# A change to a kernel

A Trainium2 kernel in raw Bass. Each change is traced through the code before it is run; then its result is given, and at the end why.

## The inputs

The reference program's inputs, by name, type and shape:

~~~text
dense_ctx: float32 [1024, 16]
ids: int32 [1024, 32]
tbl_0: float32 [1250, 64]
tbl_1: float32 [125000, 64]
tbl_2: float32 [12500, 64]
tbl_3: float32 [12500, 64]
tbl_4: float32 [1250, 64]
tbl_5: float32 [1000, 64]
tbl_6: float32 [1000, 64]
tbl_7: float32 [125000, 64]
tbl_8: float32 [1000, 64]
tbl_9: float32 [125000, 64]
tbl_10: float32 [12500, 64]
tbl_11: float32 [1250, 64]
tbl_12: float32 [1250, 64]
tbl_13: float32 [1250, 64]
tbl_14: float32 [1000, 64]
tbl_15: float32 [12500, 64]
tbl_16: float32 [1000, 64]
tbl_17: float32 [1250, 64]
tbl_18: float32 [1250, 64]
tbl_19: float32 [1250, 64]
tbl_20: float32 [1000, 64]
tbl_21: float32 [1250, 64]
tbl_22: float32 [1000, 64]
tbl_23: float32 [1000, 64]
tbl_24: float32 [12500, 64]
tbl_25: float32 [1000, 64]
tbl_26: float32 [1250, 64]
tbl_27: float32 [12500, 64]
tbl_28: float32 [1000, 64]
tbl_29: float32 [1250, 64]
tbl_30: float32 [1000, 64]
tbl_31: float32 [1000, 64]
W_top1: float32 [272, 512]
b_top1: float32 [512]
W_top2: float32 [512, 256]
b_top2: float32 [256]
W_top3: float32 [256, 1]
L0_rec_kernel: float32 [64, 496, 64]
L0_rec_W: float32 [256, 496]
L0_rec_b: float32 [256]
~~~

## The kernel

This version passes the check below.

~~~python
import numpy as np
import concourse.bass as bass
from concourse import mybir
from contextlib import ExitStack
F32 = mybir.dt.float32
F32R = mybir.dt.float32r
I32 = mybir.dt.int32
ALU = mybir.AluOpType
ACT = mybir.ActivationFunctionType
FIELDS, DIM, BATCH, DENSE = 32, 64, 1024, 16
P = 128
ROWS = 512
PASSES = BATCH // ROWS
BT = ROWS // P
BLOCKS = FIELDS // 2
NBLOCKS = PASSES * BLOCKS
UNITS = BLOCKS * BLOCKS
STEPS = UNITS // 2
NSTEPS = PASSES * STEPS
QUADS = STEPS // 2
NQUADS = PASSES * QUADS
CHUNK = 16
CHUNKS = UNITS // CHUNK
QUAD_UNITS = 4
KSLOTS = 8
BUFS = 3
AHEAD = 2
K_AHEAD = 3
XSLOTS = 6
Q_UNITS = 64
QUARTERS = UNITS // Q_UNITS
C_OUT, H1, H2 = 256, 512, 256
PAIR_ROWS = QUARTERS * P
def pass_units():
    units = []
    for n in range(BLOCKS):
        if n % 2:
            units += [(2 * n - 1, n - 1), (2 * n + 1, n)]
        for m in range(n):
            units += [(2 * n + 1, m), (2 * n, m)]
    return units
PASS_UNITS = pass_units()
def unit_pairs(unit):
    j, m = unit
    return [(i, j) if i < j else None for i in (2 * m, 2 * m + 1)]
def pij_row(w, half):
    q, v = w // Q_UNITS, w % Q_UNITS
    return P * q + 32 * (v % 4) + 2 * (v // 4) + half
def quad_block(k):
    units = PASS_UNITS[QUAD_UNITS * (k % QUADS):QUAD_UNITS * (k % QUADS + 1)]
    return k // QUADS * BLOCKS + max(j // 2 for j, _ in units)
def block_places():
    first, last = {}, {}
    for k in range(NQUADS):
        for j, _ in PASS_UNITS[QUAD_UNITS * (k % QUADS):QUAD_UNITS * (k % QUADS + 1)]:
            b = k // QUADS * BLOCKS + j // 2
            first.setdefault(b, k)
            last[b] = k
    places = {1: 0}
    for b in range(AHEAD, NBLOCKS):
        places[b] = places[b - 1] + 3
        if b < BLOCKS:
            places[b] = min(places[b], first[b - 1] + 1)
        if b >= XSLOTS:
            places[b] = max(places[b], last[b - XSLOTS] + 1)
        assert places[b] <= first[b]
    return {b: places[b] for b in range(AHEAD, NBLOCKS)}
BLOCK_PLACES = block_places()
assert len(set(BLOCK_PLACES.values())) == len(BLOCK_PLACES)
BLOCK_AT = {k: b for b, k in BLOCK_PLACES.items()}
STARTUP = [("k", 0), ("k", 1), ("x", 0), ("x", 1), ("k", 2)]
CHUNK_AT = {CHUNK // QUAD_UNITS * (c - K_AHEAD): c for c in range(K_AHEAD, CHUNKS)}
def build(nc, dense_t, ids, tables, w_pair, b_pair, w1, b1, w2, b2, w3, kraw, ident_in, sel_in, out):
    k_scratch = nc.dram_tensor("k_split", (CHUNKS, 2, 2, DIM, 1024), F32, kind="Internal").ap()
    ctx = ExitStack()
    with ctx:
        def sb(name, shape, dt=F32):
            return ctx.enter_context(nc.sbuf_tensor(name, shape, dt))
        def sem(name):
            return ctx.enter_context(nc.semaphore(name))
        xt = sb("xt", [P, NBLOCKS * ROWS])
        xr = sb("xr", [P, XSLOTS, 2, 2, ROWS], F32R)
        gathered = [sb(f"gathered{i}", [P, BT, P]) for i in range(2)]
        xsplit = [sb(f"xsplit{i}", [P, 2, ROWS], F32R) for i in range(2)]
        kslot = [sb(f"kslot{i}", [P, QUAD_UNITS, P], F32R) for i in range(KSLOTS)]
        ksplit = [sb(f"ksplit{i}", [P, 2, 1024]) for i in range(2)]
        prod = sb("prod", [P, 4, 2, ROWS])
        pij_sb = [sb(f"pij{p}", [P, QUARTERS, ROWS]) for p in range(PASSES)]
        w_eff = sb("w_eff", [P, QUARTERS, H1])
        b_eff = sb("b_eff", [P, H1 // P])
        b1_sb = sb("b1_sb", [P, H1 // P])
        bp_sb = sb("bp_sb", [P, C_OUT // P])
        ident = sb("ident", [P, P])
        sel = sb("sel", [P, 62])
        idx = sb("idx", [P, BATCH // P, FIELDS], I32)
        def part_of(start, rows, cols):
            return xt[0:rows, start:start + cols], start + cols
        second = BLOCKS * ROWS
        wp_sb, at = part_of(second, P, 2 * PAIR_ROWS)
        w1_sb, at = part_of(at, P, 2 * H1)
        wp_sb = wp_sb.rearrange("p (c n) -> p c n", c=2)
        w1_sb = w1_sb.rearrange("p (c n) -> p c n", c=2)
        assert at <= second + 4 * ROWS
        w1d_sb, at = part_of(0, DENSE, H1)
        w2_sb, at = part_of(at, P, 4 * H2)
        w2_sb = w2_sb.rearrange("p (c n) -> p c n", c=4)
        w3_sb, at = part_of(at, P, 2)
        b2_sb, at = part_of(at, P, 2)
        dense_sb, at = part_of(at, DENSE, BATCH)
        assert at <= second
        TOWER_LOADS = 5
        h1_sb = [xt[:, second + 4 * p * ROWS:second + 4 * (p + 1) * ROWS].rearrange("p (c n) -> p c n", c=4)
                 for p in range(PASSES)]
        h2_sb = [xt[:, second + (8 + 2 * p) * ROWS:second + (10 + 2 * p) * ROWS].rearrange("p (c n) -> p c n", c=2)
                 for p in range(PASSES)]
        y_sb = ksplit[0][0:1, 0, 0:BATCH]
        t_ps = ctx.enter_context(nc.psum_tensor("t_ps", [P, BUFS, 2, ROWS], F32))
        acc = ctx.enter_context(nc.psum_tensor("acc", [P, ROWS], F32))
        tp = ctx.enter_context(nc.psum_tensor("tp", [P, ROWS], F32))
        banks = [t_ps[:, i // 2, i % 2, :] for i in range(2 * BUFS)]
        consts_in = sem("consts_in")
        idx_in = sem("idx_in")
        w_in = sem("w_in")
        block_in = [sem(f"block_in{i}") for i in range(2)]
        transposed = sem("transposed")
        x_hi_done = sem("x_hi_done")
        x_lo_done = sem("x_lo_done")
        x_ready = sem("x_ready")
        kraw_in = [sem(f"kraw_in{i}") for i in range(2)]
        k_hi_done = sem("k_hi_done")
        k_lo_done = sem("k_lo_done")
        k_stored = [sem(f"k_stored{i}") for i in range(2)]
        kslot_in = [sem(f"kslot_in{i}") for i in range(KSLOTS)]
        t_ready = sem("t_ready")
        prod_ready = sem("prod_ready")
        summed = sem("summed")
        pij_ready = sem("pij_ready")
        w_eff_mm = sem("w_eff_mm")
        w_eff_done = sem("w_eff_done")
        tower_in = sem("tower_in")
        mm_done = sem("mm_done")
        act_done = sem("act_done")
        out_done = sem("out_done")
        block = ctx.enter_context(nc.Block())
        @block.sync
        def _(sp):
            def load_raw(c):
                sp.dma_start(ksplit[c % 2][:, 1, :], kraw[c, :, :]).then_inc(kraw_in[c % 2], 16)
            def store_split(c):
                sp.wait_ge(k_lo_done, c + 1)
                for a in range(2):
                    sp.dma_start(k_scratch[c, a, :, :, :].rearrange("s d x -> d s x"),
                                 ksplit[c % 2][64 * a:64 * a + 64, :, :]).then_inc(k_stored[c % 2], 16)
            def load_next_raw(c):
                sp.wait_ge(k_stored[c % 2], 32 * (c // 2 + 1))
                if c + 2 < CHUNKS:
                    load_raw(c + 2)
            def load_slot(k):
                c, v = k % QUADS * QUAD_UNITS // CHUNK, k * QUAD_UNITS % CHUNK
                src = k_scratch[c, v // 8, :, :, P * (v % 8):P * (v % 8 + QUAD_UNITS)]
                sp.dma_start(kslot[k % KSLOTS][:].rearrange("p u n -> p (u n)").bitcast(F32),
                             src.rearrange("s d x -> (s d) x")).then_inc(kslot_in[k % KSLOTS], 16)
            sp.dma_start(idx[:], ids.rearrange("(t p) f -> p t f", p=P)).then_inc(idx_in, 16)
            load_raw(0)
            load_raw(1)
            sp.dma_start(ident[:], ident_in).then_inc(consts_in, 16)
            sp.dma_start(sel[:], sel_in).then_inc(consts_in, 16)
            for dst, src in ((wp_sb, w_pair.rearrange("(c p) n -> p c n", p=P)),
                             (w1_sb, w1[0:C_OUT, :].rearrange("(c p) n -> p c n", p=P)),
                             (bp_sb[:], b_pair), (b1_sb[:], b1)):
                sp.dma_start(dst, src).then_inc(w_in, 16)
            for c in range(K_AHEAD):
                store_split(c)
                load_next_raw(c)
                if c < 2:
                    for k in range(CHUNK // QUAD_UNITS * c, CHUNK // QUAD_UNITS * (c + 1)):
                        load_slot(k)
            for k in range(NQUADS):
                if k in CHUNK_AT:
                    store_split(CHUNK_AT[k])
                if k - 2 in CHUNK_AT:
                    load_next_raw(CHUNK_AT[k - 2])
                if k + KSLOTS < NQUADS:
                    sp.wait_ge(t_ready, 2 * k + 2)
                    load_slot(k + KSLOTS)
                if k == QUADS + 4:
                    sp.wait_ge(prod_ready, STEPS)
                    for dst, src in ((w1d_sb, w1[C_OUT:C_OUT + DENSE, :]),
                                     (w2_sb, w2.rearrange("(c p) n -> p c n", p=P)),
                                     (w3_sb, w3), (b2_sb, b2), (dense_sb, dense_t)):
                        sp.dma_start(dst, src).then_inc(tower_in, 16)
            sp.wait_ge(act_done, PASSES * (4 + 2 + 1))
            sp.dma_start(out, y_sb).then_inc(out_done, 16)
            sp.wait_ge(out_done, 16)
        @block.gpsimd
        def _(pool):
            pool.wait_ge(idx_in, 16)
            for b in range(NBLOCKS):
                p, n = b // BLOCKS, b % BLOCKS
                if b >= 2:
                    pool.wait_ge(transposed, b - 1)
                for t in range(BT):
                    for half in range(2):
                        f = 2 * n + half
                        pool.indirect_dma_start(
                            out=gathered[b % 2][:, t, DIM * half:DIM * (half + 1)], out_offset=None,
                            in_=tables[f],
                            in_offset=bass.IndirectOffsetOnAxis(ap=idx[:, p * BT + t, f:f + 1], axis=0),
                        ).then_inc(block_in[b % 2], 16)
        @block.tensor
        def _(pe):
            def transpose_block(b):
                pe.wait_ge(block_in[b % 2], P * (b // 2 + 1))
                if b:
                    pe.wait_ge(x_hi_done, b)
                for t in range(BT):
                    mm = pe.transpose(tp[:, t * P:(t + 1) * P], gathered[b % 2][:, t, :], ident[:])
                mm.then_inc(transposed, 1)
            def fold_weights():
                pe.wait_ge(w_in, 64)
                for m in range(QUARTERS):
                    for c in range(2):
                        pe.matmul(banks[m], wp_sb[:, c, P * m:P * (m + 1)], w1_sb[:, c, :],
                                  start=(c == 0), stop=(c == 1))
                for m in range(H1 // P):
                    for c in range(2):
                        mm = pe.matmul(banks[4][:, m:m + 1], w1_sb[:, c, P * m:P * (m + 1)], bp_sb[:, c:c + 1],
                                       start=(c == 0), stop=(c == 1))
                mm.then_inc(w_eff_mm, 1)
            block_seen = [-1]
            def products(k):
                pe.wait_ge(kslot_in[k % KSLOTS], 16 * (k // KSLOTS + 1))
                for s in (2 * k, 2 * k + 1):
                    if s % 2 or s < 2 * BUFS:
                        if s >= BUFS:
                            pe.wait_ge(prod_ready, s - BUFS + 1)
                    for h in range(2):
                        w = 2 * s + h
                        j, m = PASS_UNITS[w % UNITS]
                        b = w // UNITS * BLOCKS + j // 2
                        if b > block_seen[0] or (quad_block(k) == b and j % 2 == 0):
                            pe.wait_ge(x_ready, 2 * b + (1 if j % 2 else 2))
                            block_seen[0] = max(b, block_seen[0])
                        for part in range(2):
                            mm = pe.matmul(t_ps[:, s % BUFS, h, :], kslot[k % KSLOTS][:, w % QUAD_UNITS, :],
                                           xr[:, b % XSLOTS, j % 2, part, :], start=(part == 0), stop=(part == 1))
                    mm.then_inc(t_ready, 1)
            def sum_over_e(k):
                c = k % (Q_UNITS // QUAD_UNITS)
                if k and c == 0:
                    pe.wait_ge(pij_ready, k * QUAD_UNITS // Q_UNITS)
                pe.wait_ge(prod_ready, 2 * k + 2)
                for g in range(QUAD_UNITS):
                    mm = pe.matmul(acc[32 * g:32 * g + 32, :], sel[:, 30 - 2 * c:62 - 2 * c],
                                   prod[:, 2 * (k % 2) + g // 2, g % 2, :],
                                   start=(c == 0), stop=(c == Q_UNITS // QUAD_UNITS - 1))
                mm.then_inc(summed, 1)
            pe.wait_ge(consts_in, 32)
            fold_weights()
            for b in range(AHEAD):
                transpose_block(b)
            pe.wait_ge(w_eff_done, 1)
            for k in range(NQUADS):
                if k in BLOCK_AT:
                    transpose_block(BLOCK_AT[k])
                products(k)
                if k:
                    sum_over_e(k - 1)
            sum_over_e(NQUADS - 1)
            count = [0]
            def layer_bank(rows, terms):
                n = count[0]
                count[0] += 1
                if n >= len(banks):
                    pe.wait_ge(act_done, n - len(banks) + 1)
                for k, (w, x) in enumerate(terms):
                    mm = pe.matmul(banks[n % len(banks)][0:rows, :], w, x, start=(k == 0), stop=(k == len(terms) - 1))
                mm.then_inc(mm_done, 1)
            pe.wait_ge(tower_in, 16 * TOWER_LOADS)
            for p in range(PASSES):
                pe.wait_ge(pij_ready, QUARTERS * (p + 1))
                for m in range(4):
                    layer_bank(P, [(w1d_sb[:, P * m:P * (m + 1)], dense_sb[:, p * ROWS:(p + 1) * ROWS])]
                               + [(w_eff[:, c, P * m:P * (m + 1)], pij_sb[p][:, c, :]) for c in range(QUARTERS)])
            for p in range(PASSES):
                pe.wait_ge(act_done, 4 * p + 4)
                for m in range(2):
                    layer_bank(P, [(w2_sb[:, c, P * m:P * (m + 1)], h1_sb[p][:, c, :]) for c in range(4)])
            for p in range(PASSES):
                pe.wait_ge(act_done, 8 + 2 * p + 2)
                layer_bank(1, [(w3_sb[:, c:c + 1], h2_sb[p][:, c, :]) for c in range(2)])
        @block.vector
        def _(dve):
            def split_k(c):
                dve.wait_ge(k_hi_done, c + 1)
                nc.vector.tensor_tensor(ksplit[c % 2][:, 1, :].bitcast(F32R), ksplit[c % 2][:, 1, :],
                                        ksplit[c % 2][:, 0, :], ALU.subtract).then_inc(k_lo_done, 1)
            def split_x(b):
                dve.wait_ge(x_hi_done, b + 1)
                nc.vector.tensor_tensor(xsplit[b % 2][:, 1, :], xt[:, b * ROWS:(b + 1) * ROWS],
                                        xsplit[b % 2][:, 0, :].bitcast(F32), ALU.subtract).then_inc(x_lo_done, 1)
            def multiply(s):
                first, m0 = s // STEPS * BLOCKS, PASS_UNITS[2 * s % UNITS][1]
                m1 = PASS_UNITS[2 * s % UNITS + 1][1]
                start = (first + m0) * ROWS
                if m0 == m1:
                    x = xt[:, start:start + ROWS].unsqueeze(1).to_broadcast([P, 2, ROWS])
                else:
                    x = xt[:, start:start + 2 * ROWS].rearrange("p (h n) -> p h n", h=2)
                dve.wait_ge(t_ready, s + 1)
                if s % 2 == 0 and s >= 4:
                    dve.wait_ge(summed, s // 2 - 1)
                nc.vector.tensor_tensor(prod[:, s % 4, :, :], t_ps[:, s % BUFS, :, :], x, ALU.mult)\
                  .then_inc(prod_ready, 1)
            for kind, n in STARTUP:
                split_x(n) if kind == "x" else split_k(n)
            for k in range(NQUADS):
                needed = k in BLOCK_AT and quad_block(k) == BLOCK_AT[k]
                if needed:
                    split_x(BLOCK_AT[k])
                multiply(2 * k)
                if k in BLOCK_AT and not needed:
                    split_x(BLOCK_AT[k])
                multiply(2 * k + 1)
                if k in CHUNK_AT:
                    split_k(CHUNK_AT[k])
        @block.scalar
        def _(act):
            def copy(dst, src):
                return nc.scalar.activation(dst, src, ACT.Copy)
            def round_k(c):
                act.wait_ge(kraw_in[c % 2], 16 * (c // 2 + 1))
                copy(ksplit[c % 2][:, 0, :].bitcast(F32R), ksplit[c % 2][:, 1, :]).then_inc(k_hi_done, 1)
            def prepare_x(b):
                act.wait_ge(transposed, b + 1)
                if b == BLOCKS:
                    act.wait_ge(w_eff_mm, 1)
                copy(xsplit[b % 2][:, 0, :], tp[:])
                copy(xt[:, b * ROWS:(b + 1) * ROWS], tp[:]).then_inc(x_hi_done, 1)
                act.wait_ge(x_lo_done, b + 1)
                for f in (1, 0):
                    for half in range(2):
                        last = copy(xr[64 * half:64 * half + 64, b % XSLOTS, f, :, :],
                                    xsplit[b % 2][64 * f:64 * f + 64, :, :].bitcast(F32))
                    last.then_inc(x_ready, 1)
            for kind, n in STARTUP:
                prepare_x(n) if kind == "x" else round_k(n)
                if (kind, n) == ("k", 1):
                    act.wait_ge(w_eff_mm, 1)
                    for m in range(QUARTERS):
                        copy(w_eff[:, m, :], banks[m])
                    for m in range(H1 // P):
                        last = nc.scalar.activation(b_eff[:, m:m + 1], banks[4][:, m:m + 1], ACT.Identity,
                                                    bias=b1_sb[:, m:m + 1])
                    last.then_inc(w_eff_done, 1)
            for k in range(NQUADS):
                if k in BLOCK_AT:
                    prepare_x(BLOCK_AT[k])
                if k in CHUNK_AT:
                    round_k(CHUNK_AT[k])
                if QUAD_UNITS * (k + 1) % Q_UNITS == 0:
                    q = QUAD_UNITS * k // Q_UNITS
                    act.wait_ge(summed, k + 1)
                    copy(pij_sb[q // QUARTERS][:, q % QUARTERS, :], acc[:]).then_inc(pij_ready, 1)
            count = [0]
            def finish(dst, rows, bias):
                n = count[0]
                count[0] += 1
                act.wait_ge(mm_done, n + 1)
                src = banks[n % len(banks)][0:rows, :]
                if bias is None:
                    copy(dst, src).then_inc(act_done, 1)
                else:
                    nc.scalar.activation(dst, src, ACT.Relu, bias=bias).then_inc(act_done, 1)
            act.wait_ge(w_eff_done, 1)
            act.wait_ge(tower_in, 16 * TOWER_LOADS)
            for p in range(PASSES):
                for m in range(4):
                    finish(h1_sb[p][:, m, :], P, b_eff[:, m:m + 1])
            for p in range(PASSES):
                for m in range(2):
                    finish(h2_sb[p][:, m, :], P, b2_sb[:, m:m + 1])
            for p in range(PASSES):
                finish(y_sb[:, p * ROWS:(p + 1) * ROWS], 1, None)
def lay_out(inputs):
    a = {k: np.asarray(v) for k, v in inputs.items()}
    rows, cols = np.triu_indices(FIELDS, k=1)
    number = {(int(i), int(j)): p for p, (i, j) in enumerate(zip(rows, cols))}
    k_in, w_in = a["L0_rec_kernel"], a["L0_rec_W"]
    kraw = np.zeros((CHUNKS, 2, DIM, CHUNK // 2, 2, DIM), k_in.dtype)
    w_pair = np.zeros((C_OUT, PAIR_ROWS), w_in.dtype)
    for w, unit in enumerate(PASS_UNITS):
        c, v = w // CHUNK, w % CHUNK
        for half, pair in enumerate(unit_pairs(unit)):
            if pair is not None:
                kraw[c, v // 8, :, v % 8, half, :] = k_in[:, number[pair], :]
                w_pair[:, pij_row(w, half)] = w_in[:, number[pair]]
    sel = np.zeros((P, 62), np.float32)
    sel[0:64, 30] = 1.0
    sel[64:128, 31] = 1.0
    def columns(x):
        return np.ascontiguousarray(x.reshape(-1, P).T)
    return {
        "dense_t": np.ascontiguousarray(a["dense_ctx"].T), "ids": a["ids"],
        **{f"tbl_{f}": a[f"tbl_{f}"] for f in range(FIELDS)},
        "w_pair": w_pair, "b_pair": columns(a["L0_rec_b"]),
        "w1": a["W_top1"], "b1": columns(a["b_top1"]), "w2": a["W_top2"], "b2": columns(a["b_top2"]),
        "w3": columns(a["W_top3"]), "kraw": kraw.reshape(CHUNKS, P, 1024),
        "ident": np.eye(P, dtype=np.float32), "sel": sel,
    }
def kernel(**inputs):
    import concourse.bacc as bacc
    from concourse.bass_utils import run_bass_kernel_spmd
    arrays = {f"{k}_dram": np.ascontiguousarray(v) for k, v in lay_out(inputs).items()}
    nc = bacc.Bacc("TRN2", target_bir_lowering=False, num_devices=1)
    d = {k[:-5]: nc.dram_tensor(k, v.shape, mybir.dt.from_np(v.dtype), kind="ExternalInput").ap()
         for k, v in arrays.items()}
    out = nc.dram_tensor("y_dram", (1, BATCH), F32, kind="ExternalOutput").ap()
    build(nc, d["dense_t"], d["ids"], [d[f"tbl_{f}"] for f in range(FIELDS)], d["w_pair"], d["b_pair"], d["w1"],
          d["b1"], d["w2"], d["b2"], d["w3"], d["kraw"], d["ident"], d["sel"], out)
    r = run_bass_kernel_spmd(nc, [arrays], core_ids=[0])
    return np.asarray(r.results[0]["y_dram"]).reshape(BATCH, 1)
~~~

## The check

Each version is built for the chip and then run in the instruction-level simulator with its race detector on. The run must end, and the outputs must be finite and agree with the reference within bounds. A version can fail by a data race, a semaphore race, a deadlock, NaN or inf, wrong values, a read of memory that it has not written, or a refusal by the build. The simulator fills memory that was never written with NaN and refuses most reads of bytes that still belong to an earlier tile.

## Change 1, to the kernel above

~~~diff
--- before.py
+++ after.py
@@ -27,6 +27,7 @@
 AHEAD = 2
 K_AHEAD = 3
 XSLOTS = 6
+EARLY = 8
 Q_UNITS = 64
 QUARTERS = UNITS // Q_UNITS
 C_OUT, H1, H2 = 256, 512, 256
@@ -60,7 +61,9 @@
     for b in range(AHEAD, NBLOCKS):
         places[b] = places[b - 1] + 3
         if b < BLOCKS:
-            places[b] = min(places[b], first[b - 1] + 1)
+            places[b] = min(places[b], max(b - 1, first[b] - 1))
+        if places[b] % (Q_UNITS // QUAD_UNITS) == Q_UNITS // QUAD_UNITS - 1:
+            places[b] -= 1
         if b >= XSLOTS:
             places[b] = max(places[b], last[b - XSLOTS] + 1)
         assert places[b] <= first[b]
@@ -68,7 +71,7 @@
 BLOCK_PLACES = block_places()
 assert len(set(BLOCK_PLACES.values())) == len(BLOCK_PLACES)
 BLOCK_AT = {k: b for b, k in BLOCK_PLACES.items()}
-STARTUP = [("k", 0), ("k", 1), ("x", 0), ("x", 1), ("k", 2)]
+STARTUP = [("k", 0), ("k", 1), ("x", 0), ("k", 2), ("x", 1)]
 CHUNK_AT = {CHUNK // QUAD_UNITS * (c - K_AHEAD): c for c in range(K_AHEAD, CHUNKS)}
 def build(nc, dense_t, ids, tables, w_pair, b_pair, w1, b1, w2, b2, w3, kraw, ident_in, sel_in, out):
     k_scratch = nc.dram_tensor("k_split", (CHUNKS, 2, 2, DIM, 1024), F32, kind="Internal").ap()
@@ -124,8 +127,11 @@
         block_in = [sem(f"block_in{i}") for i in range(2)]
         transposed = sem("transposed")
         x_hi_done = sem("x_hi_done")
+        xt_done = sem("xt_done")
         x_lo_done = sem("x_lo_done")
-        x_ready = sem("x_ready")
+        x_odd_ready = sem("x_odd_ready")
+        x_even_early = sem("x_even_early")
+        x_even_ready = sem("x_even_ready")
         kraw_in = [sem(f"kraw_in{i}") for i in range(2)]
         k_hi_done = sem("k_hi_done")
         k_lo_done = sem("k_lo_done")
@@ -212,22 +218,23 @@
             def transpose_block(b):
                 pe.wait_ge(block_in[b % 2], P * (b // 2 + 1))
                 if b:
-                    pe.wait_ge(x_hi_done, b)
+                    pe.wait_ge(xt_done, b)
+                    pe.wait_ge(x_lo_done, b)
                 for t in range(BT):
                     mm = pe.transpose(tp[:, t * P:(t + 1) * P], gathered[b % 2][:, t, :], ident[:])
                 mm.then_inc(transposed, 1)
-            def fold_weights():
-                pe.wait_ge(w_in, 64)
-                for m in range(QUARTERS):
+            def fold_weights(quarters):
+                for m in quarters:
                     for c in range(2):
                         pe.matmul(banks[m], wp_sb[:, c, P * m:P * (m + 1)], w1_sb[:, c, :],
                                   start=(c == 0), stop=(c == 1))
+            def fold_bias():
                 for m in range(H1 // P):
                     for c in range(2):
                         mm = pe.matmul(banks[4][:, m:m + 1], w1_sb[:, c, P * m:P * (m + 1)], bp_sb[:, c:c + 1],
                                        start=(c == 0), stop=(c == 1))
                 mm.then_inc(w_eff_mm, 1)
-            block_seen = [-1]
+            seen = {}
             def products(k):
                 pe.wait_ge(kslot_in[k % KSLOTS], 16 * (k // KSLOTS + 1))
                 for s in (2 * k, 2 * k + 1):
@@ -238,9 +245,14 @@
                         w = 2 * s + h
                         j, m = PASS_UNITS[w % UNITS]
                         b = w // UNITS * BLOCKS + j // 2
-                        if b > block_seen[0] or (quad_block(k) == b and j % 2 == 0):
-                            pe.wait_ge(x_ready, 2 * b + (1 if j % 2 else 2))
-                            block_seen[0] = max(b, block_seen[0])
+                        if b > seen.get(j % 2, -1):
+                            seen[j % 2] = b
+                            if j % 2:
+                                pe.wait_ge(x_odd_ready, b + 1)
+                            elif b < EARLY:
+                                pe.wait_ge(x_even_early, b + 1)
+                            else:
+                                pe.wait_ge(x_even_ready, b - EARLY + 1)
                         for part in range(2):
                             mm = pe.matmul(t_ps[:, s % BUFS, h, :], kslot[k % KSLOTS][:, w % QUAD_UNITS, :],
                                            xr[:, b % XSLOTS, j % 2, part, :], start=(part == 0), stop=(part == 1))
@@ -256,9 +268,12 @@
                                    start=(c == 0), stop=(c == Q_UNITS // QUAD_UNITS - 1))
                 mm.then_inc(summed, 1)
             pe.wait_ge(consts_in, 32)
-            fold_weights()
-            for b in range(AHEAD):
-                transpose_block(b)
+            pe.wait_ge(w_in, 64)
+            fold_weights(range(0, 3))
+            transpose_block(0)
+            fold_weights(range(3, QUARTERS))
+            fold_bias()
+            transpose_block(1)
             pe.wait_ge(w_eff_done, 1)
             for k in range(NQUADS):
                 if k in BLOCK_AT:
@@ -297,8 +312,14 @@
                                         ksplit[c % 2][:, 0, :], ALU.subtract).then_inc(k_lo_done, 1)
             def split_x(b):
                 dve.wait_ge(x_hi_done, b + 1)
-                nc.vector.tensor_tensor(xsplit[b % 2][:, 1, :], xt[:, b * ROWS:(b + 1) * ROWS],
-                                        xsplit[b % 2][:, 0, :].bitcast(F32), ALU.subtract).then_inc(x_lo_done, 1)
+                nc.vector.tensor_tensor(xsplit[b % 2][:, 1, :], tp[:], xsplit[b % 2][:, 0, :].bitcast(F32),
+                                        ALU.subtract).then_inc(x_lo_done, 1)
+                if b < EARLY:
+                    dve.wait_ge(x_lo_done, b + 1)
+                    for half in range(2):
+                        last = nc.vector.tensor_copy(xr[64 * half:64 * half + 64, b % XSLOTS, 0, :, :],
+                                                     xsplit[b % 2][0:64, :, :].bitcast(F32))
+                    last.then_inc(x_even_early, 1)
             def multiply(s):
                 first, m0 = s // STEPS * BLOCKS, PASS_UNITS[2 * s % UNITS][1]
                 m1 = PASS_UNITS[2 * s % UNITS + 1][1]
@@ -315,12 +336,12 @@
             for kind, n in STARTUP:
                 split_x(n) if kind == "x" else split_k(n)
             for k in range(NQUADS):
-                needed = k in BLOCK_AT and quad_block(k) == BLOCK_AT[k]
-                if needed:
-                    split_x(BLOCK_AT[k])
+                b = BLOCK_AT.get(k)
+                if b is not None and b < EARLY:
+                    split_x(b)
                 multiply(2 * k)
-                if k in BLOCK_AT and not needed:
-                    split_x(BLOCK_AT[k])
+                if b is not None and b >= EARLY:
+                    split_x(b)
                 multiply(2 * k + 1)
                 if k in CHUNK_AT:
                     split_k(CHUNK_AT[k])
@@ -335,17 +356,19 @@
                 act.wait_ge(transposed, b + 1)
                 if b == BLOCKS:
                     act.wait_ge(w_eff_mm, 1)
-                copy(xsplit[b % 2][:, 0, :], tp[:])
-                copy(xt[:, b * ROWS:(b + 1) * ROWS], tp[:]).then_inc(x_hi_done, 1)
+                if b - 2 in range(EARLY):
+                    act.wait_ge(x_even_early, b - 1)
+                copy(xsplit[b % 2][:, 0, :], tp[:]).then_inc(x_hi_done, 1)
+                copy(xt[:, b * ROWS:(b + 1) * ROWS], tp[:]).then_inc(xt_done, 1)
                 act.wait_ge(x_lo_done, b + 1)
-                for f in (1, 0):
+                for f in (1, 0) if b >= EARLY else (1,):
                     for half in range(2):
                         last = copy(xr[64 * half:64 * half + 64, b % XSLOTS, f, :, :],
                                     xsplit[b % 2][64 * f:64 * f + 64, :, :].bitcast(F32))
-                    last.then_inc(x_ready, 1)
+                    last.then_inc(x_odd_ready if f else x_even_ready, 1)
             for kind, n in STARTUP:
                 prepare_x(n) if kind == "x" else round_k(n)
-                if (kind, n) == ("k", 1):
+                if (kind, n) == ("x", 0):
                     act.wait_ge(w_eff_mm, 1)
                     for m in range(QUARTERS):
                         copy(w_eff[:, m, :], banks[m])
@@ -354,10 +377,10 @@
                                                     bias=b1_sb[:, m:m + 1])
                     last.then_inc(w_eff_done, 1)
             for k in range(NQUADS):
+                if k in CHUNK_AT:
+                    round_k(CHUNK_AT[k])
                 if k in BLOCK_AT:
                     prepare_x(BLOCK_AT[k])
-                if k in CHUNK_AT:
-                    round_k(CHUNK_AT[k])
                 if QUAD_UNITS * (k + 1) % Q_UNITS == 0:
                     q = QUAD_UNITS * k // Q_UNITS
                     act.wait_ge(summed, k + 1)
~~~

### Trace

1. The diff, hunk by hunk.
 - `EARLY = 8`; `block_places` gets a new cap and a shift off places that are 15 mod 16.
 - `STARTUP` puts `("k", 2)` before `("x", 1)`.
 - `x_ready` becomes `x_odd_ready`, `x_even_early`, `x_even_ready`; `xt_done` is new.
 - `transpose_block` waits on `xt_done` and `x_lo_done`; `fold_weights` is split around `transpose_block(0)`.
 - `products` waits per parity through `seen`.
 - `split_x` reads PSUM `tp` instead of `xt`, and for `b < EARLY` writes the even half of `xr` from VectorE.
 - The VectorE loop moves `split_x`.
 - `prepare_x` increments `x_hi_done` after the first copy and `xt_done` after the second.
 - The weight copies move after `("x", 0)`; `round_k` goes before `prepare_x`.

2. Places, by hand. First quads: b2 1, b3 2, b4 4, b5 6, b6 9, b7 12, b8 16, b9 20, b15 56, b16 and b17 64, b18 65, b19 66. Places: b2 min(3, max(1,0)) = 1, b3 2, b4 3, b5 5, b6 8, b7 11, b8 14, b9 17, then steps of 3 to b18 at 44. b19: 47 shifts to 46, then last[13]+1 = 49 lifts it. b20 57, b21 64, b22 67, b25 76, b26 79 shifts to 78, b31 93. All are distinct and at or below `first`, so both asserts hold.

3. Does any place deadlock against the quarter copy? ScalarE at the end of k=63 waits `summed` 64, which PE gives in iteration 64 after `products(64)`. Block 21 is placed at 64 but first used at 70. `products(64)` needs `prod_ready` 127 and blocks 16 and 17, placed at 38 and 41. VectorE does `multiply(127)` before `split_x(21)`, so the chain moves. At k=32, b14 is likewise not needed until 49. No cycle.

4. Startup. PE: folds 0 to 2, `transpose_block(0)`, fold 3, bias, `transpose_block(1)`. ScalarE: `round_k` 0 and 1, `prepare_x(0)`, then `w_eff_mm`. VectorE: `split_k` 0 and 1, `split_x(0)`, `split_k(2)`, `split_x(1)`. `transpose_block(1)` needs `xt_done` 1 and `x_lo_done` 1, both available from block 0. Raw chunk 2 follows the store of chunk 0. `w_in` 64 is still awaited before the folds. Nothing sticks.

5. Early loop, k=1. PE's `transpose_block(2)` needs both counts at 2; block 1 supplies them. ScalarE then waits `x_even_early` 1, and VectorE runs `split_x(2)` before `multiply(2)`. `products(1)` waits `x_odd_ready` 3 and `x_even_early` 3. All are reachable. At k=2 the same pattern holds one block on; block 4 is placed at k=3 but first used at k=4. `round_k(3)` at k=0 uses raw chunk 3, requested during the SP startup loop.

6. Counts of the new semaphores. `x_odd_ready` and `x_even_ready` rise only on ScalarE, `x_even_early` only on VectorE. For b=8 the wait is `x_even_ready` 1, the first increment; for b=31 it is 24, after blocks 8 to 31. Each has one ordered producer, so different increments cannot meet a wait.

7. Does `multiply` still see a finished `xt`, now that `x_hi_done` fires before that copy? Step 0 uses units (1,0) and (3,1), reading `xt` blocks 0 and 1. `t_ready` 1 follows `x_odd_ready` 2, raised by a ScalarE copy queued behind `xt` of block 1; the Trainium skill (PSUM) gives ScalarE a strict FIFO queue. Every n starts with an odd unit of block n or a pair including it, so later reads are covered too. Closed.

8. `xsplit` and `xr`. ScalarE rewrites `xsplit[b % 2]` for b=2 after `x_even_early` 1, which covers the VectorE copies of b=0; b=9 waits for 8. VectorE waits on its own `x_lo_done` before copying the low part. Slot 0 is rewritten at b=6, k=8; its readers in quad 0 precede `transposed` 7 on PE, and `x_hi_done` 7 follows that. The operands are [64, 2, 512] on both sides, SBUF to SBUF with 4-byte elements. No fault.

9. `tp` against the next transpose: `pe.wait_ge(xt_done, b)` covers both ScalarE reads and `pe.wait_ge(x_lo_done, b)` covers the VectorE read. The overwrite is ordered.

10. `tp` between its two readers. ScalarE issues `copy(xsplit[b % 2][:, 0, :], tp[:]).then_inc(x_hi_done, 1)` and straight after it `copy(xt[:, b * ROWS:(b + 1) * ROWS], tp[:]).then_inc(xt_done, 1)`. VectorE waits `x_hi_done` b+1, then reads `tp[:]` in `tensor_tensor(xsplit[b % 2][:, 1, :], tp[:], ...)`. Does anything hold VectorE until the second copy is done? Only PE waits on `xt_done`. ScalarE's `act.wait_ge(x_lo_done, b + 1)` comes after the second copy. So both engines may read the same 512 fp32 words, one 2 KiB bank across all four quadrants, at once.

11. Is two reads harmless? The Trainium skill (PSUM) says two different engines on one bank and quadrant at once raise a collision, with a ScalarE read beside a VectorE read expressly included, and that colliding readers mostly get wrong data. Before the change `x_hi_done` sat on the second copy and VectorE read `xt` in SBUF, so the overlap could not arise. For b=0, VectorE has finished `split_k(1)` or soon will, and is free when `x_hi_done` reaches 1, just as ScalarE starts the second 512-column copy. The same occurs on most of the 32 blocks.

12. Weighing. Deadlock, semaphore counts, slot reuse and the order of `xt` all close. What remains is the unordered pair of `tp` reads by ScalarE and VectorE, met at block 0. No byte is written, so a detector looking only for a write in each pair would let it through; one that applies the bank rule would stop there. The forecast is a PSUM bank conflict, with some room for a pass.

Verdict before the run: it fails with a data race (chance of passing: 36 in 100).

### Result

The version failed with a data race.

~~~text
PsumBankConflict: PSUM bank conflict (core 0): DVE READ(tp) and the earlier Activation READ(tp) both use PSUM bank 7, partitions 0-31, and nothing orders them: the earlier instruction is Activation instruction #4 and engine DVE is only synchronized with Activation instructions through #3.
Prior Instruction I-4272 : ACT Activation out=[dt.float32@xt_set:[[16384, 128], [1, 512]]] in=[dt.float32@tp_set:[[512, 128], [1, 512]], 0, 1, 0] func=ActivationFunctionType.Copy  update:S[xt_done]++1
Current Instruction I-3511 : DVE TensorTensor wait:S[x_hi_done]>=1 out=[dt.float32r@xsplit0_set+512:[[1024, 128], [1, 512]]] in=[dt.float32@tp_set:[[512, 128], [1, 512]], dt.float32@xsplit0_set:[[1024, 128], [1, 512]]] op=AluOpType.subtract  update:S[x_lo_done]++1
~~~

## Trying a fix

Steps 10 and 11 found this fault: Activation instruction #4 is the `xt` copy, DVE's subtract is released by `x_hi_done` through #3, and both read `tp` in bank 7. Moving the `xt` copy behind `x_lo_done` separates the readers and keeps VectorE's early start.

~~~diff
--- before.py
+++ after.py
@@ -360,6 +360,6 @@
                     act.wait_ge(x_even_early, b - 1)
                 copy(xsplit[b % 2][:, 0, :], tp[:]).then_inc(x_hi_done, 1)
+                act.wait_ge(x_lo_done, b + 1)
                 copy(xt[:, b * ROWS:(b + 1) * ROWS], tp[:]).then_inc(xt_done, 1)
-                act.wait_ge(x_lo_done, b + 1)
                 for f in (1, 0) if b >= EARLY else (1,):
                     for half in range(2):
~~~

`x_hi_done` orders ScalarE's first `tp` read before the subtract, and `x_lo_done` orders the subtract before the second read. The subtract needs nothing from the `xt` copy, so no cycle forms. `x_odd_ready` still follows that copy, which protects `multiply`, and no count changes. The next transpose still waits for both readers. The main risk is a second fault hidden by the stop at block 0, likely in the new VectorE copies into `xr`. Chance of passing: 85 in 100.

The patched version passed the check.

The pass confirms that ordering the two `tp` reads removes the reported fault, and shows no second fault behind it; the patched version was not run on a chip. The patch cures the fault and gives up the overlap of the `xt` copy with VectorE's subtract. Waiting for `xt_done` b+1 in `split_x` would also order the reads, but would hold the subtract behind the `xt` copy.

## Why change 1 failed

The deciding rule comes from the Trainium skill (PSUM): two engines may not use one bank and quadrant at once, reads against reads included. Before the change, `split_x` took `xt` from SBUF after the second copy, so ScalarE was the only reader of `tp`.

A chip would be harmed where the reads overlap: the skill measured collision errors and mostly wrong data for such readers.

The trace in hindsight. Steps 10 and 11 decided it, and both hold. Step 11's "most of the 32 blocks" speaks of overlap in time; the missing order holds for all 32. Step 12's doubt, whether a detector ignores read pairs, is settled: it reports them. The places, the `STARTUP` order, the counts of the new semaphores, the early `x_hi_done`, PE's waits on `xt_done` and `x_lo_done` and the early VectorE copies of steps 2 to 9 are unchanged in the patched version, which passed as a whole. Step 7's conclusion survives the patch, since the `xt` copy still comes before the copies that raise `x_odd_ready` in ScalarE's FIFO queue. In step 9, PE's wait on `x_lo_done` is now implied by its wait on `xt_done`, because ScalarE waits for `x_lo_done` before the `xt` copy.

To carry over. When a change gives a second engine an access to a PSUM bank, or moves the semaphore increment that releases it, check that each access by another engine to the same bank and quadrant is ordered before or after it, since two reads by different engines also collide.
